# A change to a kernel

A Trainium2 kernel in raw Bass. Each change is traced through the code before it is run; then its result is given, and at the end why.

## The inputs

The reference program's inputs, by name, type and shape:

~~~text
r_dense_t: float32 [512, 256]
ids: int32 [512, 26]
tbl_0: float32 [1250, 64]
tbl_1: float32 [1250, 64]
tbl_2: float32 [12500, 64]
tbl_3: float32 [125000, 64]
tbl_4: float32 [125000, 64]
tbl_5: float32 [12500, 64]
tbl_6: float32 [125000, 64]
tbl_7: float32 [12500, 64]
tbl_8: float32 [1250, 64]
tbl_9: float32 [12500, 64]
tbl_10: float32 [1000, 64]
tbl_11: float32 [1000, 64]
tbl_12: float32 [1000, 64]
tbl_13: float32 [12500, 64]
tbl_14: float32 [1000, 64]
tbl_15: float32 [12500, 64]
tbl_16: float32 [1000, 64]
tbl_17: float32 [12500, 64]
tbl_18: float32 [1250, 64]
tbl_19: float32 [1000, 64]
tbl_20: float32 [1250, 64]
tbl_21: float32 [1000, 64]
tbl_22: float32 [1000, 64]
tbl_23: float32 [12500, 64]
tbl_24: float32 [1250, 64]
tbl_25: float32 [1250, 64]
W_top1: float32 [768, 512]
b_top1: float32 [512]
W_top2: float32 [512, 256]
b_top2: float32 [256]
W_top3: float32 [256, 1]
L0_rec_Wd: float32 [128, 256]
L0_rec_gd: float32 [128]
L0_rec_bd: float32 [128]
L0_rec_Ws: float32 [128, 64]
L0_rec_gs: float32 [128]
L0_rec_bs: float32 [128]
L0_rec_Wsi: float32 [32, 26]
L0_rec_gsi: float32 [32]
L0_rec_bsi: float32 [32]
L0_rec_Wl: float32 [512, 528]
L0_rec_gl: float32 [512]
L0_rec_bl: float32 [512]
~~~

## The kernel

This version passes the check below. Parts that the changes do not touch are left out, as marked.

~~~python
from contextlib import ExitStack
import concourse.bass as bass
from concourse import mybir
F32 = mybir.dt.float32
BF16 = mybir.dt.bfloat16
F16 = mybir.dt.float16
I32 = mybir.dt.int32
ALU = mybir.AluOpType
ACT = mybir.ActivationFunctionType
AX = mybir.AxisListType
P = 128
B = 512
NF = 26
D = 64
E = 128
PR = 32
DD = 256
MAXD = 512
USED = 384
H1 = 512
H2 = 256
EPS = 1e-5
TILE = 128
NT = B // TILE
HALF = TILE // 2
NCH = HALF * NF // P
UR = 16
UPT = HALF // UR
NU = NT * UPT
CHUNKS = [range(0 if m == 0 else (UR * m * NF - 1) // P + 1, (UR * (m + 1) * NF - 1) // P + 1)
          for m in range(UPT)]
ROWS_OF = [(P * c // NF, (P * c + P - 1) // NF) for c in range(NCH)]
SW = 6
YC = 2 + PR
NG = PR // 4
NQ = 4
ZX_PARTS = 4
GP = NG // ZX_PARTS
GSL = 2 * UR // 4
NM = PR // 2
ZC = NM + 2
NK = NM // 4
N_MERGED = 4 + NM - 1
KD = USED // P
KR = DD // P
KW = KD + KR
KH = H1 // P
PACK_A = [("ident", P), ("block", P), ("wst", E), ("wssel", NCH * PR), ("selmask", NCH * SW), ("eps", 1)]
PACK_B = [("gsrep", E), ("one", 1), ("wsirep", PR * NF), ("mask9", 6), ("gd", 1), ("bd", 1),
          ("gi", 1), ("bi", 1), ("gj", NG), ("bj", NG), ("isi", PR), ("isj", NG * PR), ("isx", NG),
          ("b1", H1 // P), ("b2", H2 // P), ("gl", KD), ("bl", KD), ("w3", H2 // P)]
def columns(pack):
    at, out = 0, {}
    for name, n in pack:
        out[name] = (at, at + n)
        at += n
    return out, at
COL_A, NA = columns(PACK_A)
COL_B, NB = columns(PACK_B)
def build(nc, table, lookups, starts, pack_a, pack_b, bsrep, wdt, denset, wlt, w1, w2, out):
    with ExitStack() as ctx:
        def sb(name, shape, dt=F32):
            return ctx.enter_context(nc.sbuf_tensor(name, shape, dt))
        def ps(name, shape):
            return ctx.enter_context(nc.psum_tensor(name, shape, F32))
        def sem(name):
            return ctx.enter_context(nc.semaphore(name))
        a_sb = sb("a_sb", [P, NA])
        b_sb = sb("b_sb", [P, NB])
        def pa(name, rows=slice(0, P)):
            lo, hi = COL_A[name]
            return a_sb[rows, lo:hi]
        def pb(name, rows=slice(0, P)):
            lo, hi = COL_B[name]
            return b_sb[rows, lo:hi]
        rel = sb("rel", [P, NT, NCH, 2], I32)
        first = sb("first", [P, NT, NCH, 2], I32)
# ... lines 78 to 107 left out
        dts = sb("dts", [P, KR, B])
        dsum = sb("dsum", [P, KH, B])
        wb = sb("wb", [P, NK, MAXD])
        wm = sb("wm", [P, NCH])
# ... lines 112 to 146 left out
        pw = [ps(f"pw{i}", [P, 512]) for i in range(2)]
        pv = ps("pv", [P, 2, 512])
        pg = ps("pg", [P, 512])
        po = ps("po", [P, 512])
        ph = ps("ph", [P, 512])
        ld_rel, ld_first, ld_a, ld_b, ld_x, ld_w1, ld_w2, ld_dt, ld_bs, cleared = (
            sem(n) for n in ("ld_rel", "ld_first", "ld_a", "ld_b", "ld_x", "ld_w1", "ld_w2", "ld_dt",
                              "ld_bs", "cleared"))
        ld_wl = sem("ld_wl")
        ld_wr = sem("ld_wr")
        dense_done, dense_ready, h1_added = sem("dense_done"), sem("dense_ready"), sem("h1_added")
        placed, merged = sem("placed"), sem("merged")
        idx_ready = sem("idx_ready")
        gathered = [sem(f"gathered{u}") for u in range(NU)]
        setup_v = sem("setup_v")
        setup_pe = sem("setup_pe")
        setup_a = sem("setup_a")
        tr_done, embt_ready, q_done, prod_ready, var_ready, std_ready, inv_ready, scaled = (
            sem(n) for n in ("tr_done", "embt_ready", "q_done", "prod_ready", "var_ready", "std_ready",
                             "inv_ready", "scaled"))
        contracted, wt_ready, v_done, sq_ready, vary_ready, stdy_ready, invy_ready, t_ready = (
            sem(n) for n in ("contracted", "wt_ready", "v_done", "sq_ready", "vary_ready", "stdy_ready",
                             "invy_ready", "t_ready"))
        gram_done, zq_half, zq_ready, shuffled, z_ready, zx_ready = (
            sem(n) for n in ("gram_done", "zq_half", "zq_ready", "shuffled", "z_ready", "zx_ready"))
        o_done, ost_ready, omv_ready, ostd_ready, oinv_ready, zn_ready, znt_done, znt_ready = (
            sem(n) for n in ("o_done", "ost_ready", "omv_ready", "ostd_ready", "oinv_ready",
                             "zn_ready", "znt_done", "znt_ready"))
        h1_done, h1_ready, h2_done, h2_ready, y_done, y_ready = (
            sem(n) for n in ("h1_done", "h1_ready", "h2_done", "h2_ready", "y_done", "y_ready"))
        stored = sem("stored")
        def kof(u):
            t, m = divmod(u, UPT)
            return (t * NCH + CHUNKS[m][0]) * 2, 2 * len(CHUNKS[m])
        def h1_sums(t, o):
            if t == NT - 1:
                return (pq[:, 0:P], pw[0][:, 0:P], pw[1][:, 0:P], pv[:, 0, 0:P])[o]
            return ph[:, o * P:(o + 1) * P]
        def d_bank(o):
            return (pg[:, :], ph[:, :], pv[:, 0, :], pv[:, 1, :])[o]
        def z_out():
            return pg[:, GSL * YC:GSL * YC + (NK + 1) * 2 * UR].rearrange("p (g b) -> p g b", b=2 * UR)
        block = ctx.enter_context(nc.Block())
        def numbered(*names):
            return {n: i + 1 for i, n in enumerate(names)}
        V = numbered(
            "wsum1", "wmean1", "wsc", "selsum", "selmean", "selc", "g2", "wvf", "wsum", "wsumsum", "wmean", "rest0",
            "xst", "xmv", "xinv", "xnmr", "g31", "sel0", "part0",
            "left0", "part1", "left1", "part2", "bs9_0", "ws9_0", "bs9_1", "ws9_1",
            "bs9_2", "ws9_2", "bs9_s1", "ws9_s1", "ws9r", "sel", "win0", "win1", "win2", "win3", "below",
            "gibj", "gjbi", "gij", "mxi", "mxj", "mxs", "mxx", "mx", "gab", "gall", "gma", "gboth",
            "gnone", "gmb", "mw0", "mw1", "mw2", "mw")
        PES = numbered(
            "wsct", "g", "x", "g31", "xt", "xs", "wx")
        AS = numbered(
            "table", "wsce", "xstd", "xn", "ones", "xt", "xs", "m0", "m1", "m2", "m3",
            "xrows", "wx0", "wx")
        @block.sync
        def _(sp):
            sp.dma_start(rel[:, :, :, :], lookups).then_inc(ld_rel, 16)
            sp.dma_start(first[:, :, :, :], starts).then_inc(ld_first, 16)
            sp.dma_start(a_sb[:, :], pack_a).then_inc(ld_a, 16)
            sp.dma_start(b_sb[:, :], pack_b).then_inc(ld_b, 16)
            sp.dma_start(rest[:, 0:E], bsrep).then_inc(ld_bs, 16)
            sp.dma_start(wds[:, :, :], wdt).then_inc(ld_x, 16)
            sp.dma_start(dts[:, :, :], denset).then_inc(ld_dt, 16)
            sp.dma_start(w1s[:, KD:KW, :], w1[:, KD:KW, :]).then_inc(ld_wr, 16)
            for q in range(4):
                n, lo = (NK, NK) if q < 3 else (NK - 1, NK + 1)
                at = PR * ((q + 1) % 4)
                sp.dma_start(wb[PR * q:PR * q + PR, 0:n, :], wlt[at:at + PR, lo:lo + n, :]).then_inc(placed, 16)
            sp.dma_start(wb[3 * PR:P, NK - 1, :], wlt[3 * PR:P, NG - 1, :]).then_inc(placed, 16)
            for q in range(4):
                lo = 0 if q < 3 else 1
                at = PR * ((q + 1) % 4)
                sp.dma_start(mw[PR * q:PR * q + PR, 0:NK, :], wlt[at:at + PR, lo:lo + NK, :]).then_inc(merged, 16)
            sp.wait_ge(placed, 16 * 5)
            for r in range(NM - 1):
                at = PR * ((r + 1) % 4) + NM
                sp.dma_start(wb[r:P:PR, 0:NK, :], wlt[at:at + NM, (r + 1) // 4, :].rearrange("(g q) d -> q g d", q=4)
                             ).then_inc(merged, 16)
            for g in range(NG):
                if g:
                    sp.wait_ge(ld_wl, 16 * g)
                sp.dma_start(wl[:, g, :], wlt[:, g, :]).then_inc(ld_wl, 16)
            sp.wait_ge(ld_wl, 16 * NG)
            for c in range(KD):
                if c:
                    sp.wait_ge(ld_w1, 16 * c)
                sp.dma_start(w1s[:, c, :], w1[:, c, :]).then_inc(ld_w1, 16)
            sp.wait_ge(ld_w1, 16 * KD)
            sp.dma_start(w2s[:, :, :], w2).then_inc(ld_w2, 16)
            sp.wait_ge(y_ready, NT)
            sp.dma_start(out, yrow[:, :]).then_inc(stored, 16)
            sp.wait_ge(stored, 16)
        @block.gpsimd
        def _(pool):
            pool.memset(zx[:, :], 0.0).then_inc(cleared, 1)
            pool.wait_ge(cleared, 1)
            pool.memset(zx[96:97, :], 1.0).then_inc(cleared, 1)
            pool.wait_ge(cleared, 2)
            pool.memset(mx[:, :, :], 0.0).then_inc(cleared, 1)
# ... lines 249 to 253 left out
            pool.wait_ge(idx_ready, 1)
            for u in range(NU):
                k0, nk = kof(u)
                for k in range(k0, k0 + nk):
# ... lines 258 to 261 left out
        def _(pe):
            def transposes(u):
                k0, nk = kof(u)
                pe.wait_ge(gathered[u], 16 * nk)
                if u:
                    pe.wait_ge(prod_ready, u)
                else:
                    pe.wait_ge(ld_a, 16)
                for c in range(nk // 2):
                    mm = pe.transpose(pq[:, c * P:(c + 1) * P],
                                      emb[:, k0 + 2 * c:k0 + 2 * c + 2, :].rearrange("p s d -> p (s d)"), pa("ident"))
                mm.then_inc(tr_done, 1)
            def quadratic(u):
                pe.wait_ge(embt_ready, u + 1)
                _, nk = kof(u)
                for c in range(nk // 2):
                    mm = pe.matmul(pq[:, c * P:(c + 1) * P], embt[u % 2][:, c * P:(c + 1) * P], g2[:, :],
                                   start=True, stop=True)
                mm.then_inc(q_done, 1)
            def contract(u):
                t, m = divmod(u, UPT)
                pe.wait_ge(scaled, u + 1)
                if u < 2:
                    pe.wait_ge(setup_v, V["sel" if u else "sel0"])
                if u:
                    pe.wait_ge(wt_ready, u)
                for c in CHUNKS[m]:
                    b0, b1 = ROWS_OF[c]
                    k = (t * NCH + c) * 2
                    lhs = emb[:, k:k + 2, :].rearrange("p s d -> p (s d)")
                    for mm_ in (m, m + 1):
                        lo, hi = max(b0, UR * mm_), min(b1 + 1, UR * (mm_ + 1))
                        if lo >= hi:
                            continue
                        mm = pe.matmul(pw[(t * UPT + mm_) % 2][:, (lo - UR * mm_) * PR:(hi - UR * mm_) * PR],
                                       lhs, sel[:, c, lo - b0:hi - b0, :].rearrange("p j q -> p (j q)"),
                                       start=(mm_ > m or (m == 0 and c == 0)), stop=True, skip_group_check=True)
                mm.then_inc(contracted, 1)
            def expand_bias(u):
                if u == 0:
                    pe.wait_ge(setup_v, V["ws9r"])
                    pe.wait_ge(dense_ready, KH)
                else:
                    pe.wait_ge(t_ready, 2 * u)
                for s in range(2):
                    half = slice(D * s, D * s + D)
                    pe.matmul(pv[:, s, :], bs9[half, :], ws9r[half, :, :].rearrange("p b q -> p (b q)"),
                              start=True, stop=False)
            def expand(u):
                pe.wait_ge(wt_ready, u + 1)
                for s in range(2):
                    half = slice(D * s, D * s + D)
                    pe.matmul(pv[:, s, :], wvf[half, :], wt[u % 2][half, :], start=False, stop=True
                              ).then_inc(v_done, 1)
            def gram(u):
                t, m = divmod(u, UPT)
                pe.wait_ge(t_ready, 2 * u + 2)
                if u == 0:
                    pe.wait_ge(setup_a, AS["xt"])
                    pe.wait_ge(setup_a, AS["ones"])
                if u:
                    pe.wait_ge(zq_ready, u)
                for s in range(2):
                    for j in range(UR):
                        b = t * TILE + s * HALF + UR * m + j
                        q, slot = j % 4, s * 4 + j // 4
                        mm = pe.matmul(pg[32 * q:32 * q + 32, slot * YC:(slot + 1) * YC],
                                       tt[:, b, 0:PR], tt[:, b, :], start=True, stop=True)
                mm.then_inc(gram_done, 1)
            def shuffle(u):
                pe.wait_ge(zq_ready, u + 1)
                if u:
                    pe.wait_ge(z_ready, u)
                    pe.wait_ge(zx_ready, u)
                out = z_out()
                for q in range(4):
                    eye = pa("ident")[:, 32 * q:32 * q + 32]
                    for j in range(4):
                        n = NK + 1 if j < 2 else NK
                        mm = pe.matmul(out[32 * j:32 * j + 32, 0:n, q:2 * UR:4], eye,
                                       zq[u % 2][:, j:j + 4 * n - 3:4, :], start=True, stop=True)
                mm.then_inc(shuffled, 1)
            def flat_linear(t, g):
                if g == 0:
                    pe.wait_ge(z_ready, UPT * (t + 1))
                    if t:
                        pe.wait_ge(znt_ready, t)
                    else:
                        pe.wait_ge(setup_a, AS["wx"])
                        pe.wait_ge(setup_v, V["mw"])
                if g < NK:
                    pe.matmul(po[:, :], zs[t % 2][:, g, :], mw[:, g, :], start=(g == 0), stop=False)
                else:
                    pe.wait_ge(zx_ready, UPT * (t + 1))
                    pe.matmul(po[:, :], zx[:, t * TILE:(t + 1) * TILE], mw[:, g, :], start=False, stop=True
                              ).then_inc(o_done, 1)
            def z_transposes(t):
                pe.wait_ge(zn_ready, t + 1)
                for c in range(KD):
                    mm = pe.transpose(po[:, c * P:(c + 1) * P], zn[:, c * P:(c + 1) * P], pa("ident"))
                mm.then_inc(znt_done, 1)
            def top1_dense():
                t = NT - 1
                pe.wait_ge(prod_ready, NU)
                pe.wait_ge(wt_ready, NU)
                pe.wait_ge(t_ready, 2 * NU)
                for o in range(KH):
                    pe.matmul(h1_sums(t, o), pa("ident"), dsum[:, o, t * TILE:(t + 1) * TILE], start=True, stop=False,
                              skip_group_check=True)
            def top1(t, o):
                if o == 0:
                    pe.wait_ge(znt_ready, t + 1)
                    if t == 0:
                        pe.wait_ge(ld_w1, 16 * KD)
                    elif t < NT - 1:
                        pe.wait_ge(y_ready, t)
                for c in range(KD):
                    mm = pe.matmul(h1_sums(t, o), w1s[:, c, o * P:(o + 1) * P], znt[:, c, :],
                                   start=(c == 0 and t < NT - 1), stop=(c == KD - 1), skip_group_check=True)
                mm.then_inc(h1_done, 1)
            def top2(t, c):
                pe.wait_ge(h1_ready, t + 1 if t < NT - 1 else t + c + 1)
                if t == 0 and c == 0:
                    pe.wait_ge(ld_w2, 16)
                if t == NT - 1 and c == 0:
                    pe.wait_ge(y_ready, t)
                for o in range(H2 // P):
                    mm = pe.matmul(ph[:, o * P:(o + 1) * P], w2s[:, c, o * P:(o + 1) * P], h1[:, c, :],
                                   start=(c == 0 and o == 0), stop=(c == KH - 1), skip_group_check=True)
                if c == KH - 1:
                    mm.then_inc(h2_done, 1)
            def top3(t):
                pe.wait_ge(h2_ready, t + 1)
                for c in range(H2 // P):
                    mm = pe.matmul(ph[0:1, 0:P], pb("w3")[:, c:c + 1], h2[:, c, :],
                                   start=(c == 0), stop=(c == H2 // P - 1))
                mm.then_inc(y_done, 1)
            def transpose_ws():
                pe.wait_ge(ld_a, 16)
                pe.wait_ge(setup_v, V["wsc"])
                pe.transpose(po[:, 0:P], wsc[:, :], pa("ident")).then_inc(setup_pe, 1)
            def g_product():
                pe.wait_ge(setup_a, AS["wsce"])
                pe.matmul(po[:, 0:P], wsce[:, :], wsce[:, :], start=True, stop=True).then_inc(setup_pe, 1)
            def x_product():
                pe.wait_ge(setup_v, V["g2"])
                pe.wait_ge(ld_x, 16)
                pe.wait_ge(ld_dt, 16)
                for t in range(NT):
                    for c in range(KR):
                        mm = pe.matmul(po[:, t * E:(t + 1) * E], dts[:, c, t * TILE:(t + 1) * TILE], wds[:, c, :],
                                       start=(c == 0), stop=(c == KR - 1))
                mm.then_inc(setup_pe, 1)
            def last_scale():
                pe.wait_ge(ld_b, 16)
                pe.matmul(pw[1][3 * PR:P, 0:1], pb("isi", slice(0, PR))[:, PR - 1:PR].broadcast_to([PR, PR]),
                          pb("gi", slice(0, PR)), start=True, stop=True).then_inc(setup_pe, 1)
            def dense_rows(o):
                if o == 0:
                    pe.wait_ge(ld_wr, 16)
                for c in range(KR):
                    mm = pe.matmul(d_bank(o), w1s[:, KD + c, o * P:(o + 1) * P], dts[:, c, :],
                                   start=(c == 0), stop=(c == KR - 1))
                mm.then_inc(dense_done, 1)
            def x_transposes():
                pe.wait_ge(setup_a, AS["xn"])
                for t in range(NT):
                    mm = pe.transpose(po[:, t * TILE:(t + 1) * TILE], xn[:, t, :], pa("ident"))
                mm.then_inc(setup_pe, 1)
            def x_sums():
                pe.wait_ge(setup_a, AS["xt"])
                pe.wait_ge(setup_a, AS["ones"])
                pe.matmul(po[64:65, 0:B], tt[:, 0, PR + 1:YC], tt[:, :, PR], start=True, stop=True).then_inc(setup_pe, 1)
            def zx_weights(part):
                if part == 0:
                    pe.wait_ge(setup_a, AS["xs"])
                    pe.wait_ge(setup_v, V["mx"])
                    pe.wait_ge(ld_wl, 16 * NG)
                for g in range(GP * part, GP * part + GP):
                    mm = pe.matmul(po[:, :], mx[:, g, :], wl[:, g, :], start=(g == 0), stop=(g == NG - 1))
                if part == ZX_PARTS - 1:
                    mm.then_inc(setup_pe, 1)
            transpose_ws()
            g_product()
            x_product()
            last_scale()
            x_transposes()
            for i in range(-2, NU + 1):
                t, k = i // UPT - 1, i % UPT
                if 0 <= i < NU:
                    expand_bias(i)
                    expand(i)
                if 0 <= i + 1 < NU:
                    contract(i + 1)
                if 0 <= t and k == 0:
                    flat_linear(t, 0)
                if 0 <= t and k == 1:
                    flat_linear(t, 3)
                    flat_linear(t, 4)
                if 0 < t and k == 2:
                    top2(t - 1, 2)
                    top2(t - 1, 3)
                if 0 <= t and k == 3:
                    top1(t, 0)
                    top1(t, 1)
                if i in (2, 3):
                    zx_weights(2 * i - 4)
                if 0 <= i + 2 < NU:
                    transposes(i + 2)
                if 0 <= t and k == 0:
                    flat_linear(t, 1)
                if 0 < t and k == 1:
                    top2(t - 1, 0)
                if 0 <= t and k == 2:
                    z_transposes(t)
                if 0 <= t and k == 3:
                    top1(t, 2)
                if i == -1:
                    x_sums()
                if 0 <= i + 2 < NU:
                    quadratic(i + 2)
                if 0 <= i < NU:
                    gram(i)
                if i in (-2, -1):
                    dense_rows(2 * i + 4)
                    dense_rows(2 * i + 5)
                if 0 <= t and k == 0:
                    flat_linear(t, 2)
                if 0 < t and k == 1:
                    top2(t - 1, 1)
                if 0 < t and k == 2:
                    top3(t - 1)
                if 0 <= t and k == 3:
                    top1(t, 3)
                if i in (2, 3):
                    zx_weights(2 * i - 3)
                if 0 <= i < NU:
                    shuffle(i)
            flat_linear(NT - 1, 3)
            flat_linear(NT - 1, 4)
            top2(NT - 2, 0)
            top2(NT - 2, 1)
            top2(NT - 2, 2)
            top2(NT - 2, 3)
            top1_dense()
            z_transposes(NT - 1)
            top3(NT - 2)
            top1(NT - 1, 0)
            top1(NT - 1, 1)
            top1(NT - 1, 2)
            top1(NT - 1, 3)
            top2(NT - 1, 0)
            top2(NT - 1, 1)
            top2(NT - 1, 2)
            top2(NT - 1, 3)
            top3(NT - 1)
        @block.scalar
        def _(act):
            def embt_copy(u):
                act.wait_ge(tr_done, u + 1)
                if u >= 2:
                    act.wait_ge(q_done, u - 1)
                _, nk = kof(u)
                n = nk // 2 * P
                act.activation(embt[u % 2][:, 0:n], pq[:, 0:n], ACT.Copy).then_inc(embt_ready, 1)
            def std_rows(u):
                k0, nk = kof(u)
                act.wait_ge(var_ready, u + 1)
                act.activation(std[:, k0:k0 + nk], var[:, k0:k0 + nk], ACT.Sqrt, bias=pa("eps")).then_inc(std_ready, 1)
            def wt_copy(u):
                act.wait_ge(contracted, u + 1)
                if u >= 2:
                    act.wait_ge(v_done, 2 * u - 2)
                act.activation(wt[u % 2][:, :], pw[u % 2][:, :], ACT.Copy).then_inc(wt_ready, 1)
            def squares(u, s):
                act.wait_ge(v_done, 2 * u + s + 1)
                if u:
                    act.wait_ge(vary_ready, 2 * u - 1 + s)
                act.activation(sq[:, s, :], pv[:, s, :], ACT.Square, scale=float(PR) ** -0.5).then_inc(sq_ready, 1)
            def std_y(u):
                act.wait_ge(vary_ready, 2 * u + 2)
                if u >= 2:
                    act.wait_ge(invy_ready, u - 1)
                act.activation(stdy[u % 2][:, :], vary[u % 2][:, :], ACT.Sqrt, bias=pa("eps")).then_inc(stdy_ready, 1)
            def zq_base(u):
                act.wait_ge(gram_done, u + 1)
                if u >= 2:
                    act.wait_ge(shuffled, u - 1)
                act.activation(zq[u % 2][:, :, :],
                               pg[:, 0:GSL * YC].rearrange("p (l c) -> p c l", c=YC)[:, NM:YC, :], ACT.Copy
                               ).then_inc(zq_half, 1)
            def z_copy(u):
                t, m = divmod(u, UPT)
                act.wait_ge(shuffled, u + 1)
                if m == 0 and t >= 2:
                    act.wait_ge(o_done, t - 1)
                dst = zs[t % 2][:, :, :].rearrange("p g (s r) -> p g s r", s=2)[:, :, :, UR * m:UR * m + UR]
                act.activation(dst, z_out()[:, 0:NK, :].rearrange("p g (s r) -> p g s r", s=2), ACT.Copy
                               ).then_inc(z_ready, 1)
            def zx_copy(u):
                t, m = divmod(u, UPT)
                dst = zx[0:64, t * TILE:(t + 1) * TILE].rearrange("p (s r) -> p s r", s=2)[:, :, UR * m:UR * m + UR]
                if u == 0:
                    act.wait_ge(cleared, 3)
                act.activation(dst, z_out()[0:64, NK, :].rearrange("p (s r) -> p s r", s=2), ACT.Copy
                               ).then_inc(zx_ready, 1)
            def std_o(t):
                act.wait_ge(omv_ready, t + 1)
                act.activation(ostd[:, :], omv[:, 1:2], ACT.Sqrt, bias=pa("eps")).then_inc(ostd_ready, 1)
            def relu1_tile(t):
                act.wait_ge(h1_added, t + 1)
                if t:
                    act.wait_ge(h2_done, t)
                act.activation(h1[:, :, :], h1p[:, :, :], ACT.Relu).then_inc(h1_ready, 1)
            def relu1_last(o):
                t = NT - 1
                if o == 0:
                    act.wait_ge(h2_done, t)
                act.wait_ge(h1_done, KH * t + o + 1)
                act.activation(h1[:, o, :], h1_sums(t, o), ACT.Relu).then_inc(h1_ready, 1)
            def relu2(t):
                act.wait_ge(h2_done, t + 1)
                for o in range(H2 // P):
                    last = act.activation(h2[:, o, :], ph[:, o * P:(o + 1) * P], ACT.Relu,
                                          bias=pb("b2")[:, o:o + 1])
                last.then_inc(h2_ready, 1)
            def load_table():
                act.wait_ge(ld_a, 16)
                act.activation(ostd[:, :], pa("eps"), ACT.Sqrt).then_inc(setup_a, 1)
            def wsce_copy():
                act.wait_ge(setup_pe, PES["wsct"])
                act.activation(wsce[:, :], po[:, 0:P], ACT.Copy).then_inc(setup_a, 1)
            def ones():
                act.wait_ge(ld_b, 16)
                act.activation(tt[:, :, PR + 1], pb("one").broadcast_to([P, B]), ACT.Copy).then_inc(setup_a, 1)
            def dense_copy(o):
                if o == 0:
                    act.wait_ge(ld_b, 16)
                act.wait_ge(dense_done, o + 1)
                act.activation(dsum[:, o, :], d_bank(o), ACT.Identity, bias=pb("b1")[:, o:o + 1]
                               ).then_inc(dense_ready, 1)
            def std_x():
                act.wait_ge(setup_v, V["xmv"])
                act.activation(xstd[:, :], xmv[:, :, 1], ACT.Sqrt, bias=pa("eps")).then_inc(setup_a, 1)
            def x_norm():
                act.wait_ge(setup_v, V["xnmr"])
                for t in range(NT):
                    last = act.activation(xn[:, t, :], po[:, t * E:(t + 1) * E], ACT.Identity,
                                          bias=xnmr[:, t:t + 1], scale=xinv[:, t:t + 1])
                last.then_inc(setup_a, 1)
            def x_affine():
                act.wait_ge(setup_pe, PES["xt"])
                act.activation(tt[:, :, PR], po[:, :], ACT.Identity, bias=pb("bd"), scale=pb("gd")).then_inc(setup_a, 1)
            def x_sums_copy():
                act.wait_ge(setup_pe, PES["xs"])
                act.wait_ge(cleared, 3)
                act.activation(zx[64:65, :], po[64:65, 0:B], ACT.Copy).then_inc(setup_a, 1)
            def zx_weights_copy():
                act.wait_ge(setup_pe, PES["wx"])
                act.activation(mw[32:64, NK, :], po[32:64, :], ACT.Copy).then_inc(setup_a, 1)
                act.activation(mw[64:P, NK, :], po[64:P, :], ACT.Copy).then_inc(setup_a, 1)
            def scale_x_rows():
                act.wait_ge(setup_v, V["gij"])
                act.wait_ge(ld_wl, 16 * NG)
                act.activation(mw[0:PR, NK, :], wl[0:PR, 0, :], ACT.Copy, scale=gij[0:PR, 0:1]).then_inc(setup_a, 1)
            def scale_merged(g):
                act.wait_ge(setup_v, V["gma"])
                act.wait_ge(merged, 16 * N_MERGED)
                act.activation(mw[:, g, :], mw[:, g, :], ACT.Copy, scale=gma[:, g:g + 1]).then_inc(setup_a, 1)
            load_table()
            wsce_copy()
            std_x()
            x_norm()
            ones()
            x_affine()
            for i in range(-2, NU + 1):
                t, k = i // UPT - 1, i % UPT
                if 0 <= i < NU:
                    squares(i, 0)
                    squares(i, 1)
                if 0 <= t and k == 2:
                    std_o(t)
                if 0 <= i + 1 < NU:
                    wt_copy(i + 1)
                if 0 <= i < NU:
                    std_y(i)
                if i == 0:
                    x_sums_copy()
                if 0 <= i + 2 < NU:
                    embt_copy(i + 2)
                if i == -2:
                    dense_copy(0)
                    dense_copy(1)
                if i == -1:
                    dense_copy(2)
                    dense_copy(3)
                if 0 < t and k == 0:
                    relu1_tile(t - 1)
                if 0 < t and k == 2:
                    relu2(t - 1)
                if 0 <= i < NU:
                    zq_base(i)
                if 0 <= i + 2 < NU:
                    std_rows(i + 2)
                if 0 <= i < NU:
                    z_copy(i)
                    zx_copy(i)
                if i == 2:
                    scale_merged(0)
                    scale_merged(1)
                    scale_merged(2)
                    scale_merged(3)
                if i == 3:
                    scale_x_rows()
                    zx_weights_copy()
            relu2(NT - 2)
            std_o(NT - 1)
            relu1_last(0)
            relu1_last(1)
            relu1_last(2)
            relu1_last(3)
            relu2(NT - 1)
        @block.vector
        def _(dve):
            def products(u):
                k0, nk = kof(u)
                dve.wait_ge(q_done, u + 1)
                if u:
                    dve.wait_ge(var_ready, u)
                dve.tensor_tensor(prod[:, 0:nk * D], pq[:, 0:nk * D],
                                  emb[:, k0:k0 + nk, :].rearrange("p k d -> p (k d)"), ALU.mult
                                  ).then_inc(prod_ready, 1)
                dve.wait_ge(prod_ready, u + 1)
                dve.tensor_reduce(var[:, k0:k0 + nk], prod[:, 0:nk * D].rearrange("p (k d) -> p k d", d=D),
                                  AX.X, ALU.add).then_inc(var_ready, 1)
            def scale_rows(u):
                k0, nk = kof(u)
                dve.wait_ge(std_ready, u + 1)
                dve.reciprocal(inv[:, k0:k0 + nk], std[:, k0:k0 + nk]).then_inc(inv_ready, 1)
                dve.wait_ge(inv_ready, u + 1)
                dve.tensor_tensor(emb[:, k0:k0 + nk, :], emb[:, k0:k0 + nk, :],
                                  inv[:, k0:k0 + nk].unsqueeze(2).broadcast_to([P, nk, D]), ALU.mult
                                  ).then_inc(scaled, 1)
            def var_y(u, s):
                dve.wait_ge(sq_ready, 2 * u + s + 1)
                if u >= 2:
                    dve.wait_ge(stdy_ready, u - 1)
                dve.tensor_reduce(vary[u % 2][:, s * UR:(s + 1) * UR], sq[:, s, :].rearrange("p (b q) -> p b q", q=PR),
                                  AX.X, ALU.add).then_inc(vary_ready, 1)
            def scale_y(u, s):
                t, m = divmod(u, UPT)
                if s == 0:
                    dve.wait_ge(stdy_ready, u + 1)
                    dve.reciprocal(invy[u % 2][:, :], stdy[u % 2][:, :]).then_inc(invy_ready, 1)
                    dve.wait_ge(invy_ready, u + 1)
                b = t * TILE + s * HALF + UR * m
                dve.tensor_tensor(
                    tt[:, b:b + UR, 0:PR], pv[:, s, :].rearrange("p (b q) -> p b q", q=PR),
                    invy[u % 2][:, s * UR:(s + 1) * UR].unsqueeze(2).broadcast_to([P, UR, PR]), ALU.mult
                    ).then_inc(t_ready, 1)
            def zq_merge(u):
                dve.wait_ge(zq_half, u + 1)
                dve.copy_predicated(
                    zq[u % 2][:, 0:NM, :], below[:, :].unsqueeze(2).broadcast_to([P, NM, GSL]),
                    pg[:, 0:GSL * YC].rearrange("p (l c) -> p c l", c=YC)[:, 0:NM, :]).then_inc(zq_ready, 1)
            def stats(t):
                dve.wait_ge(o_done, t + 1)
                dve.bn_stats(ost[:, :], po[:, :]).then_inc(ost_ready, 1)
                dve.wait_ge(ost_ready, t + 1)
                dve.bn_aggr(omv[:, :], ost[:, :]).then_inc(omv_ready, 1)
            def normalise(t):
                dve.wait_ge(ostd_ready, t + 1)
                dve.reciprocal(oinv[:, :], ostd[:, :]).then_inc(oinv_ready, 1)
                dve.wait_ge(oinv_ready, t + 1)
                dve.tensor_scalar(zn[:, :], po[:, 0:USED], omv[:, 0:1], oinv[:, :], ALU.subtract, ALU.mult
                                  ).then_inc(zn_ready, 1)
            def znt_scale(t):
                dve.wait_ge(znt_done, t + 1)
                if t:
                    dve.wait_ge(h1_done, KH * t)
                for c in range(KD):
                    last = dve.tensor_scalar(znt[:, c, :], po[:, c * P:(c + 1) * P], pb("gl")[:, c:c + 1],
                                             pb("bl")[:, c:c + 1], ALU.mult, ALU.add)
                last.then_inc(znt_ready, 1)
            def y_copy(t):
                dve.wait_ge(y_done, t + 1)
                dve.tensor_copy(yrow[:, t * TILE:(t + 1) * TILE], ph[0:1, 0:P]).then_inc(y_ready, 1)
            def done(name, ins, needed=True):
                ins.then_inc(setup_v, 1)
                if needed:
                    dve.wait_ge(setup_v, V[name])
            def centre_ws():
                dve.wait_ge(ld_a, 16)
                done("wsum1", dve.tensor_reduce(mean1[:, :], pa("wst"), AX.X, ALU.add))
                done("wmean1", dve.tensor_scalar(mean1[:, :], mean1[:, :], 1.0 / E, None, ALU.mult))
                done("wsc", dve.tensor_scalar(wsc[:, :], pa("wst"), mean1[:, :], None, ALU.subtract))
# ... lines 758 to 763 left out
            def spread_wsi():
                done("sel0", spread(CHUNKS[0]))
            def spread(chunks):
                c = slice(chunks[0], chunks[-1] + 1)
                return dve.tensor_tensor(
                    sel[:, c, :, :], wsel[:, c, :].unsqueeze(2).broadcast_to([P, len(chunks), SW, PR]),
                    pa("selmask").rearrange("p (c j) -> p c j", j=SW)[:, c, :].unsqueeze(3)
                    .broadcast_to([P, len(chunks), SW, PR]), ALU.mult)
            def spread_wsi_rest():
                done("sel", spread(range(CHUNKS[1][0], NCH)))
            def g_blocks():
                dve.wait_ge(setup_pe, PES["g"])
                done("g2", dve.tensor_tensor(g2[:, :], po[:, 0:P], pa("block"), ALU.mult))
# ... lines 777 to 784 left out
            def x_factors():
                dve.wait_ge(setup_a, AS["xstd"])
                done("xinv", dve.reciprocal(xinv[:, :], xstd[:, :]))
                done("xnmr", dve.scalar_tensor_tensor(out=xnmr[:, :], in0=xmv[:, :, 0], scalar=-1.0, in1=xinv[:, :],
                                                      op0=ALU.mult, op1=ALU.mult))
            def expand_weights():
                dve.wait_ge(ld_b, 16)
                done("wvf", dve.tensor_tensor(wvf[:, :], wsc[:, :], pb("gsrep"), ALU.mult))
# ... lines 793 to 799 left out
            def split_bias():
                dve.wait_ge(ld_bs, 16)
                for i in range(3):
                    done(f"part{i}", dve.tensor_copy(part[i][:, :], rest[:, :]))
                    if i < 2:
                        done(f"left{i}", dve.tensor_tensor(rest[:, :], rest[:, :], part[i][:, :], ALU.subtract))
            def bias_products():
                m9 = pb("mask9")
                done("bs9_0", needed=False, ins=dve.tensor_scalar(bs9[:, :], part[0][:, 0:E], m9[:, 0:1], None, ALU.mult))
                done("ws9_0", dve.tensor_scalar(ws9[:, :], part[0][:, E:E + PR], m9[:, 3:4], None, ALU.mult))
                for i in (1, 2):
                    done(f"bs9_{i}", needed=False, ins=dve.scalar_tensor_tensor(
                        out=bs9[:, :], in0=part[i][:, 0:E], scalar=m9[:, i:i + 1], in1=bs9[:, :],
                        op0=ALU.mult, op1=ALU.add))
                    done(f"ws9_{i}", dve.scalar_tensor_tensor(
                        out=ws9[:, :], in0=part[i][:, E:E + PR], scalar=m9[:, 3 + i:4 + i], in1=ws9[:, :],
                        op0=ALU.mult, op1=ALU.add))
                done("bs9_s1", needed=False, ins=dve.tensor_copy(bs9[D:P, :], bs9[0:D, :]))
                done("ws9_s1", dve.tensor_copy(ws9[D:P, :], ws9[0:D, :]))
                done("ws9r", dve.tensor_copy(ws9r[:, :, :], ws9[:, :].unsqueeze(1).broadcast_to([P, UR, PR])))
            def z_weights():
                dve.wait_ge(ld_b, 16)
                dve.wait_ge(cleared, 3)
                done("gibj", needed=False, ins=dve.tensor_scalar(gibj[:, :], pb("bj"), pb("gi"), None, ALU.mult))
                done("gjbi", needed=False, ins=dve.tensor_scalar(gjbi[:, :], pb("gj"), pb("bi"), None, ALU.mult))
                done("gij", dve.tensor_scalar(gij[:, :], pb("gj"), pb("gi"), None, ALU.mult))
                done("mxi", needed=False, ins=dve.tensor_tensor(mxt[:, :, :], pb("isi").unsqueeze(1).broadcast_to([P, NG, PR]),
                                              gibj[:, :].unsqueeze(2).broadcast_to([P, NG, PR]), ALU.mult))
                done("mxj", dve.tensor_tensor(mx[:, :, PR:2 * PR], pb("isj").rearrange("p (g q) -> p g q", q=PR),
                                              gjbi[:, :].unsqueeze(2).broadcast_to([P, NG, PR]), ALU.mult))
                done("mxs", dve.tensor_tensor(mx[:, :, PR:2 * PR], mx[:, :, PR:2 * PR], mxt[:, :, :], ALU.add))
                done("mxx", needed=False, ins=dve.tensor_scalar(mx[:, :, 64], pb("isx"), pb("bi"), None, ALU.mult))
                done("mx", dve.tensor_scalar(mx[:, :, 96], pb("bj"), pb("bi"), float(E), ALU.mult, ALU.mult))
            def merge_mask():
                dve.wait_ge(ld_b, 16)
                w, n = pb("isi"), PR
                for i, size in enumerate((1, 2, 4)):
                    n -= size
                    done(f"win{i}", dve.tensor_tensor(win[i][:, 0:n], w[:, 0:n], w[:, size:n + size], ALU.add))
                    w = win[i]
                done("win3", dve.tensor_tensor(win[3][:, 0:NM], w[:, 1:NM + 1], w[:, 9:NM + 9], ALU.add))
                dve.wait_ge(cleared, 3)
                done("below", dve.tensor_copy(below[:, :], win[3][:, 0:NM]))
            def merged_scales():
                gj = pb("gj")
                for q in range(4):
                    rows = slice(PR * q, PR * q + PR)
                    dve.tensor_copy(gpick[rows, :], win[3][rows, q:NM:4])
                    dve.tensor_copy(gsame[rows, :], pb("isi", rows)[:, q:NM:4])
                    if q < 3:
                        dve.tensor_copy(gab[rows, :], gj[PR * q + PR:PR * q + 2 * PR, :])
                done("gab", dve.tensor_copy(gab[3 * PR:P, 0:2 * NK - 1], gj[0:PR, 1:2 * NK]))
                done("gall", dve.tensor_scalar(gab[:, :], gab[:, :], pb("gi"), None, ALU.mult))
                done("gma", dve.tensor_tensor(gma[:, :], gab[:, 0:NK], gpick[:, :], ALU.mult))
                done("gboth", dve.tensor_tensor(gsame[:, :], gsame[:, :], gpick[:, :], ALU.add))
                done("gnone", dve.tensor_scalar(gsame[:, :], gsame[:, :], -1.0, 1.0, ALU.mult, ALU.add))
                done("gmb", dve.tensor_tensor(gmb[:, :], gab[:, NK:2 * NK], gsame[:, :], ALU.mult))
            def last_scale():
                dve.wait_ge(setup_pe, PES["g31"])
                done("g31", needed=False, ins=dve.tensor_copy(gab[3 * PR:P, 2 * NK - 1:2 * NK], pw[1][3 * PR:P, 0:1]))
            def merge_weights():
                for g in range(NK):
                    dve.wait_ge(setup_a, AS[f"m{g}"])
                    done("mw" if g == NK - 1 else f"mw{g}", needed=False, ins=dve.scalar_tensor_tensor(
                        out=mw[:, g, :], in0=wb[:, g, :], scalar=gmb[:, g:g + 1], in1=mw[:, g, :],
                        op0=ALU.mult, op1=ALU.add))
            def add_dense(t):
                dve.wait_ge(h1_done, KH * (t + 1))
                if t:
                    dve.wait_ge(h1_ready, t)
                dve.tensor_tensor(h1p[:, :, :], ph[:, :].rearrange("p (o b) -> p o b", b=TILE),
                                  dsum[:, :, t * TILE:(t + 1) * TILE], ALU.add).then_inc(h1_added, 1)
            centre_ws()
            centre_wsi()
            g_blocks()
            expand_weights()
            wsi_sums()
            x_stats()
            x_factors()
            last_scale()
            spread_wsi()
            split_bias()
            bias_products()
            for i in range(-2, NU + 1):
                t, k = i // UPT - 1, i % UPT
                if 0 < t and k == 3:
                    y_copy(t - 1)
                if 0 <= i < NU:
                    var_y(i, 0)
                    var_y(i, 1)
                if 0 <= t and k == 2:
                    normalise(t)
                if 0 <= i < NU:
                    scale_y(i, 0)
                    scale_y(i, 1)
                if 0 <= i + 2 < NU:
                    products(i + 2)
                if 0 <= i < NU:
                    zq_merge(i)
                if 0 <= i + 2 < NU:
                    scale_rows(i + 2)
                if i == -2:
                    spread_wsi_rest()
                if i == -1:
                    merge_mask()
                if i == 0:
                    z_weights()
                if i == 1:
                    merged_scales()
                if i == 3:
                    merge_weights()
                if 0 <= t and k == 1 and t < NT - 1:
                    stats(t)
                if 0 <= t and k == 2:
                    znt_scale(t)
                if 0 <= t and k == 3:
                    add_dense(t)
            stats(NT - 1)
            normalise(NT - 1)
            znt_scale(NT - 1)
            y_copy(NT - 2)
            y_copy(NT - 1)
TABLES = [f"tbl_{f}" for f in range(NF)]
def kernel(**inputs):
    import numpy as _np
    import concourse.bacc as _bacc
    from concourse import mybir as _mybir
    from concourse.bass_utils import run_bass_kernel_spmd as _run
    f = {k: _np.asarray(v) for k, v in inputs.items()}
    tables = [f[n] for n in TABLES]
    offsets = _np.concatenate([[0], _np.cumsum([x.shape[0] for x in tables])[:-1]]).astype(_np.int32)
# ... lines 931 to 934 left out
    def rep(v):
        return _np.broadcast_to(v.reshape(1, -1), (P, v.size))
    wsi = f["L0_rec_Wsi"]
    pick = _np.arange(SW)[None, None, :] == (rb - _np.array([b for b, _ in ROWS_OF])[None, :])[:, :, None]
# ... lines 939 to 962 left out
    def packed(pack):
        out = _np.zeros((P, sum(n for _, n in pack)), _np.float32)
        at = 0
        for name, n in pack:
            out[:, at:at + n] = cols[name]
            at += n
        return out
    tri = (i_of[:, None] + 1) * i_of[:, None] // 2 + j_of
    wl = _np.where((j_of <= i_of[:, None])[:, :, None], f["L0_rec_Wl"].T[_np.where(j_of <= i_of[:, None], tri, 0)], zero)
# ... lines 972 to 985 left out
    args = {k: nc.dram_tensor(k, v.shape, _mybir.dt.from_np(v.dtype), kind="ExternalInput").ap()
            for k, v in arrays.items()}
    out = nc.dram_tensor("out", (1, B), _mybir.dt.float32, kind="ExternalOutput").ap()
    build(nc, out=out, **args)
    r = _run(nc, [arrays], core_ids=[0])
    return _np.asarray(r.results[0]["out"]).reshape(B, 1)
~~~

## The check

Each version is built for the chip and then run in the instruction-level simulator with its race detector on. The run must end, and the outputs must be finite and agree with the reference within bounds. A version can fail by a data race, a semaphore race, a deadlock, NaN or inf, wrong values, a read of memory that it has not written, or a refusal by the build. The simulator fills memory that was never written with NaN and refuses most reads of bytes that still belong to an earlier tile.

## Change 1, to the kernel above

~~~diff
--- before.py
+++ after.py
@@ -183,7 +183,7 @@
                 return (pq[:, 0:P], pw[0][:, 0:P], pw[1][:, 0:P], pv[:, 0, 0:P])[o]
             return ph[:, o * P:(o + 1) * P]
         def d_bank(o):
-            return (pg[:, :], ph[:, :], pv[:, 0, :], pv[:, 1, :])[o]
+            return (pg[:, :], ph[:, :])[o % 2]
         def z_out():
             return pg[:, GSL * YC:GSL * YC + (NK + 1) * 2 * UR].rearrange("p (g b) -> p g b", b=2 * UR)
         block = ctx.enter_context(nc.Block())
@@ -211,16 +211,21 @@
             sp.dma_start(wds[:, :, :], wdt).then_inc(ld_x, 16)
             sp.dma_start(dts[:, :, :], denset).then_inc(ld_dt, 16)
             sp.dma_start(w1s[:, KD:KW, :], w1[:, KD:KW, :]).then_inc(ld_wr, 16)
+            sp.wait_ge(ld_wr, 16)
             for q in range(4):
+                if q:
+                    sp.wait_ge(placed, 16 * q)
                 n, lo = (NK, NK) if q < 3 else (NK - 1, NK + 1)
                 at = PR * ((q + 1) % 4)
                 sp.dma_start(wb[PR * q:PR * q + PR, 0:n, :], wlt[at:at + PR, lo:lo + n, :]).then_inc(placed, 16)
             sp.dma_start(wb[3 * PR:P, NK - 1, :], wlt[3 * PR:P, NG - 1, :]).then_inc(placed, 16)
+            sp.wait_ge(placed, 16 * 5)
             for q in range(4):
+                if q:
+                    sp.wait_ge(merged, 16 * q)
                 lo = 0 if q < 3 else 1
                 at = PR * ((q + 1) % 4)
                 sp.dma_start(mw[PR * q:PR * q + PR, 0:NK, :], wlt[at:at + PR, lo:lo + NK, :]).then_inc(merged, 16)
-            sp.wait_ge(placed, 16 * 5)
             for r in range(NM - 1):
                 at = PR * ((r + 1) % 4) + NM
                 sp.dma_start(wb[r:P:PR, 0:NK, :], wlt[at:at + NM, (r + 1) // 4, :].rearrange("(g q) d -> q g d", q=4)
@@ -300,7 +305,6 @@
             def expand_bias(u):
                 if u == 0:
                     pe.wait_ge(setup_v, V["ws9r"])
-                    pe.wait_ge(dense_ready, KH)
                 else:
                     pe.wait_ge(t_ready, 2 * u)
                 for s in range(2):
@@ -320,7 +324,10 @@
                     pe.wait_ge(setup_a, AS["xt"])
                     pe.wait_ge(setup_a, AS["ones"])
                 if u:
-                    pe.wait_ge(zq_ready, u)
+                    pe.wait_ge(z_ready, u)
+                    pe.wait_ge(zx_ready, u)
+                else:
+                    pe.wait_ge(dense_ready, KH)
                 for s in range(2):
                     for j in range(UR):
                         b = t * TILE + s * HALF + UR * m + j
@@ -419,6 +426,8 @@
             def dense_rows(o):
                 if o == 0:
                     pe.wait_ge(ld_wr, 16)
+                if o >= 2:
+                    pe.wait_ge(dense_ready, o - 1)
                 for c in range(KR):
                     mm = pe.matmul(d_bank(o), w1s[:, KD + c, o * P:(o + 1) * P], dts[:, c, :],
                                    start=(c == 0), stop=(c == KR - 1))
@@ -446,61 +455,59 @@
             x_product()
             last_scale()
             x_transposes()
-            for i in range(-2, NU + 1):
+            for i in range(-3, NU + 1):
                 t, k = i // UPT - 1, i % UPT
                 if 0 <= i < NU:
                     expand_bias(i)
                     expand(i)
+                if 0 <= i - 1 < NU:
+                    gram(i - 1)
                 if 0 <= i + 1 < NU:
                     contract(i + 1)
-                if 0 <= t and k == 0:
-                    flat_linear(t, 0)
                 if 0 <= t and k == 1:
-                    flat_linear(t, 3)
-                    flat_linear(t, 4)
+                    flat_linear(t, 2)
                 if 0 < t and k == 2:
                     top2(t - 1, 2)
                     top2(t - 1, 3)
                 if 0 <= t and k == 3:
                     top1(t, 0)
-                    top1(t, 1)
                 if i in (2, 3):
                     zx_weights(2 * i - 4)
-                if 0 <= i + 2 < NU:
-                    transposes(i + 2)
-                if 0 <= t and k == 0:
-                    flat_linear(t, 1)
-                if 0 < t and k == 1:
-                    top2(t - 1, 0)
+                if 0 <= i - 1 < NU:
+                    shuffle(i - 1)
+                if 0 <= i + 3 < NU:
+                    transposes(i + 3)
+                if 0 <= t and k == 1:
+                    flat_linear(t, 3)
                 if 0 <= t and k == 2:
                     z_transposes(t)
                 if 0 <= t and k == 3:
-                    top1(t, 2)
-                if i == -1:
-                    x_sums()
-                if 0 <= i + 2 < NU:
-                    quadratic(i + 2)
-                if 0 <= i < NU:
-                    gram(i)
+                    top1(t, 1)
+                if 0 <= i + 3 < NU:
+                    quadratic(i + 3)
                 if i in (-2, -1):
                     dense_rows(2 * i + 4)
                     dense_rows(2 * i + 5)
                 if 0 <= t and k == 0:
-                    flat_linear(t, 2)
-                if 0 < t and k == 1:
+                    flat_linear(t, 0)
+                    flat_linear(t, 1)
+                if 0 < t and k == 0:
+                    top2(t - 1, 0)
                     top2(t - 1, 1)
+                if 0 <= t and k == 1:
+                    flat_linear(t, 4)
                 if 0 < t and k == 2:
                     top3(t - 1)
                 if 0 <= t and k == 3:
+                    top1(t, 2)
                     top1(t, 3)
+                if i == 1:
+                    x_sums()
                 if i in (2, 3):
                     zx_weights(2 * i - 3)
-                if 0 <= i < NU:
-                    shuffle(i)
+            flat_linear(NT - 1, 2)
             flat_linear(NT - 1, 3)
             flat_linear(NT - 1, 4)
-            top2(NT - 2, 0)
-            top2(NT - 2, 1)
             top2(NT - 2, 2)
             top2(NT - 2, 3)
             top1_dense()
@@ -634,38 +641,38 @@
             x_norm()
             ones()
             x_affine()
-            for i in range(-2, NU + 1):
+            for i in range(-3, NU + 1):
                 t, k = i // UPT - 1, i % UPT
+                if i == 2:
+                    x_sums_copy()
                 if 0 <= i < NU:
                     squares(i, 0)
                     squares(i, 1)
                 if 0 <= t and k == 2:
                     std_o(t)
+                if 0 <= i - 1 < NU:
+                    zq_base(i - 1)
+                if 0 <= i < NU:
+                    std_y(i)
                 if 0 <= i + 1 < NU:
                     wt_copy(i + 1)
-                if 0 <= i < NU:
-                    std_y(i)
-                if i == 0:
-                    x_sums_copy()
-                if 0 <= i + 2 < NU:
-                    embt_copy(i + 2)
+                if 0 <= i + 3 < NU:
+                    embt_copy(i + 3)
+                if 0 <= i - 1 < NU:
+                    z_copy(i - 1)
+                    zx_copy(i - 1)
+                if 0 < t and k == 0:
+                    relu1_tile(t - 1)
+                if 0 < t and k == 2:
+                    relu2(t - 1)
+                if 0 <= i + 3 < NU:
+                    std_rows(i + 3)
                 if i == -2:
                     dense_copy(0)
                     dense_copy(1)
                 if i == -1:
                     dense_copy(2)
                     dense_copy(3)
-                if 0 < t and k == 0:
-                    relu1_tile(t - 1)
-                if 0 < t and k == 2:
-                    relu2(t - 1)
-                if 0 <= i < NU:
-                    zq_base(i)
-                if 0 <= i + 2 < NU:
-                    std_rows(i + 2)
-                if 0 <= i < NU:
-                    z_copy(i)
-                    zx_copy(i)
                 if i == 2:
                     scale_merged(0)
                     scale_merged(1)
@@ -673,6 +680,7 @@
                     scale_merged(3)
                 if i == 3:
                     scale_x_rows()
+                if i == 4:
                     zx_weights_copy()
             relu2(NT - 2)
             std_o(NT - 1)
@@ -880,29 +888,27 @@
             spread_wsi()
             split_bias()
             bias_products()
-            for i in range(-2, NU + 1):
+            for i in range(-3, NU + 1):
                 t, k = i // UPT - 1, i % UPT
                 if 0 < t and k == 3:
                     y_copy(t - 1)
                 if 0 <= i < NU:
                     var_y(i, 0)
                     var_y(i, 1)
+                if 0 <= i - 1 < NU:
+                    zq_merge(i - 1)
                 if 0 <= t and k == 2:
                     normalise(t)
                 if 0 <= i < NU:
                     scale_y(i, 0)
                     scale_y(i, 1)
-                if 0 <= i + 2 < NU:
-                    products(i + 2)
-                if 0 <= i < NU:
-                    zq_merge(i)
-                if 0 <= i + 2 < NU:
-                    scale_rows(i + 2)
+                if 0 <= i + 3 < NU:
+                    products(i + 3)
+                    scale_rows(i + 3)
                 if i == -2:
                     spread_wsi_rest()
-                if i == -1:
+                if i == 0:
                     merge_mask()
-                if i == 0:
                     z_weights()
                 if i == 1:
                     merged_scales()
~~~

### Trace

1. The diff in order.
 - `d_bank`: four banks become `pg`, `ph` by `o % 2`.
 - SP queue: waits added on `ld_wr`, `placed`, `merged` between the `wb` and `mw` loads.
 - `expand_bias(0)`: drops `dense_ready`.
 - `gram`: waits `z_ready`/`zx_ready` instead of `zq_ready`; u=0 waits `dense_ready` 4.
 - `dense_rows`: o>=2 waits `dense_ready` o-1.
 - PE loop: starts at -3; front end at i+3, gram/shuffle at i-1; flat_linear, top1 and top2 slots move; `x_sums` moves to i=1; tail adjusted.
 - ACT loop: the same shifts; `x_sums_copy` at i=2, `zx_weights_copy` at i=4.
 - DVE loop: the same shifts; `zq_merge(i-1)`, `merge_mask` at i=0.

2. Dense banks. dense_rows(0), (1) fill `pg` and `ph` at i=-2; (2) waits `dense_ready` 1 (copy of 0 done) and (3) waits 2. ACT copies 0,1 at i=-2 and 2,3 at i=-1, so nothing circles. `pv` is no longer touched by the dense part, so expand_bias(0) needs no dense wait. `pg` is next written by gram(0), which waits `dense_ready` 4; `ph` is next written by top1(0,0), later on PE. DVE reads `dsum` after `h1_done`, itself behind gram(0).

3. SP waits. `placed`: at q=1,2,3 exactly q DMAs are issued before the wait for 16q, so no other increment can meet it; five are issued before 80. `merged`: waits 16, 32, 48 after 1, 2, 3 DMAs. The total is 4+15=19=`N_MERGED`. Each wait concerns DMAs already issued, so SP cannot block itself.

4. Does gram(u) overwrite `pg` while `zq_merge(u-1)` reads it, now that `zq_ready` is gone? gram(u) waits `z_ready` u; z_copy(u-1) waits `shuffled` u; shuffle(u-1) waits `zq_ready` u. The merge is therefore complete. `zx_ready` u closes the other ACT reader. For shuffle(u) the `zq_ready` u+1 wait covers both readers of the gram columns. The bank conflict closes too: 8*34=272 plus 5*32=160 gives 432 columns, one bank, and PE writes it only when ACT and DVE are out.

5. Cycle hunt, middle trip i=6 (t=0, k=2). PE expand(6) needs `wt_ready` 7 (wt_copy(6), ACT i=5). gram(5) needs `t_ready` 12 (scale_y(5), DVE i=5). contract(7) needs `scaled` 8 (scale_rows(7), DVE i=4). ACT squares(6), then std_o(0) needs stats(0) from DVE i=5, which needs flat_linear(0,4), PE i=5. zq_base(5) follows. DVE var_y(6), zq_merge(5), normalise(0), scale_y(6) need zq_base(5), std_o(0), std_y(6), all reachable. PE shuffle(5) follows the merge, then transposes(9) needs `prod_ready` 9 (products(8), DVE i=5); embt_copy(9), z_transposes(0), quadratic(9), products(9), std_rows(9) and scale_rows(9) follow.

6. Does the earlier DVE wait in scale_rows(i+3) close a ring through relu1 or relu2, which precede std_rows? At k=0 relu1_tile(t-1) waits `h1_added` t, from add_dense at the previous trip's end. At k=2 relu2(t-1) waits `h2_done` t, from top2(t-1,3), which PE issues before shuffle and which needs only `h1_ready` t. Neither waits for the current DVE trip. z_copy at t>=2, m=0 waits `o_done` t-1, met four trips earlier.

7. First trips. i=-3: transposes(0), embt_copy(0), quadratic(0), products(0), std_rows(0), scale_rows(0). i=-1: contract(0) waits `scaled` 1 and `sel0`; wt_copy(0) follows. i=0: expand(0), contract(1) waiting `sel`, which DVE finished at i=-2. The rest of `sel` is written in other chunks than contract(0) reads. contract(0) may write `pw[1]`, which last_scale used; `g31` precedes `sel0` in `setup_v`, so that read is past.

8. Numbered semaphores. `setup_pe`: x_transposes 5, x_sums 6 (i=1), zx_weights 7 (i=3). `setup_a`: xt 6, xs 7 at the head of i=2, m0..m3 8..11, xrows 12 at i=3, wx 14 at i=4. `setup_v`: sel, window and `below`, the z weights, then merged_scales, in the order of `V`. zq_merge(0) at i=1 comes after `below` at i=0.

9. `po`. x_sums writes it at PE i=1 after `xt`; zx_weights(0) at i=2 waits `xs`. Parts 0..3 run over i=2,3 with no flat_linear yet. flat_linear(0,0) at i=4 waits `wx` 14, so the copy is done; before it ACT needs only embt, shuffle and var signals that PE and DVE give without flat_linear. Each later t waits `znt_ready` t.

10. Does the moved x_sums race with scale_y? It reads `tt[:, :, PR]` and `tt[:, 0, PR+1:YC]` while DVE may write `tt[:, b:b+UR, 0:PR]`. Column 32 and 33 against 0..31: no common byte. This overlap in time is new, since at i=-1 it preceded every scale_y. An exact detector accepts it; the passing code already has unordered DMAs on interleaved partitions `wb[r:P:PR]`, which suggests exactness, at least across partitions.

11. `ph`. k=3: top1(t,0) waits `y_ready` t (t>0), given by y_copy(t-1) first on DVE, fed by top3(t-1) at k=2. top1 orders 0,1,2,3, each group finished before the next start clears bits, and no other `ph` write lies between. Then add_dense, relu1_tile at k=0, top2(t,0) and (1) at that k=0 behind `h1_ready`, (2),(3) at k=2, relu2, top3, y_copy. Each reader is awaited.

12. Last trip i=16: gram(15), shuffle(15), flat_linear(3,0),(3,1), top2(2,0),(2,1). The tail has flat 2,3,4 and top2(2,2),(2,3), so every piece occurs once; ACT and DVE also handle unit 15 at i=16. top1_dense waits `prod_ready` 16, `wt_ready` 16, `t_ready` 32. relu2(2) gets `h2_done` 3 before std_o(3); z_transposes(3) then runs, and top3(2) feeds y_copy(2), after znt_scale(3). No ring.

13. Double buffers. `wt[u%2]` waits `v_done` 2u-2, `embt` waits `q_done` u-1, `zq` waits `shuffled` u-1, and `stdy`/`vary` keep their waits; all are unit-numbered and survive the shift. `std` and `inv` are indexed by k0; their declarations are left out, as are parts of centre_wsi, wsi_sums, x_stats and the host code, which the diff does not touch.

14. The forecast is a pass. The riskiest new access is gram's write of `pg` without `zq_ready`, closed by `pe.wait_ge(z_ready, u)` through `pe.wait_ge(zq_ready, u + 1)` in shuffle. The remaining doubt is the interleaved `tt` read in x_sums.

Verdict before the run: it passes the check (chance of passing: 88 in 100).

### Result

The version passed the check. It also gave the right result on a Trainium2 chip.

## Why change 1 passed

A near version deadlocked:

~~~text
DeadlockException: Deadlock detected!
simulate(): machine quiescent with 5 timeline(s) still parked — deadlock:
  Core 0: ACT waits for PE, PE waits for ACT.
  Core 0: ACT is stuck at I-1964 (EventSemaphore, just before kernel.py:533): tr_done (Sem137) is 5 and must be >= 6. PE I-689 (Matmult, kernel.py:276) would add 1, but comes 23 instructions after I-663, where PE is stuck; 10 more instructions would add to it.
  Core 0: PE is stuck at I-663 (EventSemaphore, just before kernel.py:450): setup_a (Sem136) is 6 and must be >= 7. ACT I-1973 (Activation, kernel.py:625) would add 1, but comes 6 instructions after I-1964, where ACT is stuck; 7 more instructions would add to it.
[cut]
~~~

From that version to this one:

~~~diff
--- before.py
+++ after.py
@@ -644,4 +644,6 @@
             for i in range(-3, NU + 1):
                 t, k = i // UPT - 1, i % UPT
+                if i == 2:
+                    x_sums_copy()
                 if 0 <= i < NU:
                     squares(i, 0)
@@ -673,5 +675,4 @@
                     dense_copy(3)
                 if i == 2:
-                    x_sums_copy()
                     scale_merged(0)
                     scale_merged(1)
~~~

The result holds because ACT issues `x_sums_copy()` at the head of trip i=2, before `embt_copy(5)`.

On PE, `zx_weights(0)` comes before `transposes(5)` in that trip. It blocks on `pe.wait_ge(setup_a, AS["xs"])`, value 7, which only `x_sums_copy` supplies. The copy needs `PES["xs"]`, value 6, and PE has already issued `x_sums()` at the end of i=1. It also needs `cleared` 3, which the Pool memsets give. So `setup_a` reaches 7, `zx_weights(0)` and `zx_weights(1)` can proceed, and `transposes(5)` follows part 0.

The near version placed `x_sums_copy()` in the later `if i == 2:` block, after `embt_copy(5)`. Its message shows the ring. ACT I-1964 needs `tr_done` 6 and sees 5. The increment, PE I-689, comes after I-663, where PE needs `setup_a` 7 and sees 6. The increment for that, ACT I-1973, comes 6 instructions after I-1964. Neither queue can skip its blocked wait.

The kernel before the change was protected differently: `x_sums_copy()` stood at i=0, two trips before `zx_weights(0)`. The deciding rule, in-order waits closing a cycle, comes from the code and the message.

The trace in hindsight. The forecast was right, but the place where the near version broke was only grazed. Step 8 puts "xs 7 at the head of i=2" and step 9 says `zx_weights(0)` waits for it. Neither sets that copy against `embt_copy(5)`, which waits for `transposes(5)` behind `zx_weights(0)`. Step 14 instead names the `pg` write, whose chain through `z_ready` and `shuffled` is sound. Recounted, one list is too short: step 9 says that ACT needs only embt, shuffle and var signals before `zx_weights_copy`, but it also waits for `v_done`, `contracted` and `gram_done`, among others. PE gives these too without `flat_linear`, so the step's conclusion stands. Step 10 rested in part on a guess about how exact the detector is; the pass settles that it accepts the `tt` read beside `scale_y`. Step 13 left the declarations of `std` and `inv` open; the pass shows no fault there in this run.

To carry over. When software-pipelined work moves between trips on several in-order queues, place each one-off setup copy against the other waits of its own trip: it must precede any wait whose producer stands behind the consumer of that copy.
